# A change to a kernel

A Trainium2 kernel in raw Bass. Each change is traced through the code before it is run; then its result is given, and at the end why.

## The reference

~~~python
import numpy as np
import jax
import jax.numpy as jnp
def _softmax(x, axis=-1):
    return jax.nn.softmax(x, axis=axis)
def _gelu(x):
    return jax.nn.gelu(x, approximate=True)
def _silu(x):
    return jax.nn.silu(x)
def _sigmoid(x):
    return jax.nn.sigmoid(x)
def _layernorm(x, axis=-1, eps=1e-05):
    m = jnp.mean(x, axis=axis, keepdims=True)
    v = jnp.var(x, axis=axis, keepdims=True)
    return (x - m) / jnp.sqrt(v + eps)
def _scatter_add(tgt, idx, src, axis=0):
    return tgt.at[idx].add(src)
def _segment_sum(src, seg, n):
    return jax.ops.segment_sum(src, seg, n)
kernel_name = 'mk_rec_standalone_d1_rec_r8_f1486a'
def setup_inputs(seed: int=0):
    np.random.seed(seed)
    _w = jnp.asarray
    def _rec_inputs():
        import jax
        import jax.numpy as jnp
        _rk = jax.random.key(seed)
        r_feature = -0.0002422 + 0.999987 * jax.random.normal(jax.random.fold_in(_rk, 1), (2048, 200, 64), jnp.float32)
        return r_feature
    r_feature = _rec_inputs()
    def _L0_rec_setup():
        import jax, jax.numpy as jnp
        import numpy as np
        B, F, E = (256, 200, 64)
        key = jax.random.key(seed)
        k1, k2 = jax.random.split(key)
        feature = jax.random.normal(k1, (B, F, E), dtype=jnp.float32)
        weight = 0.01 * jax.random.normal(k2, (F, E, E), dtype=jnp.float32)
        return {'feature': feature, 'weight': weight}
    _L0_rec_all = _L0_rec_setup()
    _L0_rec_in = {k: v for k, v in _L0_rec_all.items() if k in ('weight',)}
    del _L0_rec_all
    return {'r_feature': r_feature, 'L0_rec_weight': _L0_rec_in['weight']}
def reference(r_feature, L0_rec_weight):
    import jax
    import jax.numpy as jnp
    def _L0_rec_ref(feature, weight):
        import jax, jax.numpy as jnp
        import numpy as np
        B, F, E = (256, 200, 64)
        bilinear = jnp.einsum('bie,ied->bid', feature, weight)
        out = jnp.einsum('bid,bjd->bij', bilinear, feature)
        return out
    y = _L0_rec_ref(r_feature, L0_rec_weight)
    return y
_drawn_inputs = setup_inputs
def setup_inputs(seed=0):
    import zlib
    import numpy as np
    out = dict(_drawn_inputs(seed))
    spreads = {}
    factors = {}
    for name, (base, spread) in spreads.items():
        noise = np.random.default_rng([zlib.crc32(name.encode()), seed]).standard_normal(out[name].shape)
        drawn = base * np.exp(spread * noise) if base else spread * noise
        out[name] = jnp.asarray(drawn.astype(out[name].dtype))
    for name, factor in factors.items():
        out[name] = (out[name] * factor).astype(out[name].dtype)
    return out
~~~

## The kernel

This version passes the check below.

~~~python
from contextlib import ExitStack
import concourse.bass as bass
from concourse import mybir
from concourse.alu_op_type import AluOpType as ALU
F32 = mybir.dt.float32
def feature_interaction(nc, feature, weight, out):
    B, F, E = feature.shape
    NB = 128
    BLOCKS = B // NB
    FH = F // 2
    C = 4
    R = 4
    LINES = FH // C
    GROUPS = [8] * (FH // 8) + [FH % 8]
    NG = len(GROUPS)
    QUADS = NB // R
    PB = 2
    SETS_B = NB // PB
    XSLOTS = 2
    TILES = 4
    OSLOTS = 12
    WSLOTS = 3
    REST = 4
    FA = FH // 16 * 16
    BUNDLES = [range(2 * v, 2 * v + 2) for v in range(NG // 2 - 1)] + [range(NG // 2 * 2 - 2, NG)]
    NV = len(BUNDLES)
    XPAIRS = max(sum(GROUPS[u] for u in bundle) for bundle in BUNDLES)
    assert 2 * E == 128 and B % NB == 0 and FH % 8 == C and R == 2 * PB
    assert PB * F <= 512 and OSLOTS % REST == 0 and SETS_B % REST == 0
    feature_v = feature.rearrange("b f e -> b (f e)")
    weight_v = weight.rearrange("(m h) e d -> h e m d", h=2)
    out_v = out.rearrange("b (m h) j -> m b (h j)", h=2)
    transposed_at = {3: 0, 10: 1, 19: 2, 29: 3, 40: 4, 50: 5}
    weighed_at = {10: 0, 19: 1, 29: 2, 40: 3, 50: 4, 59: 5}
    assert sorted(transposed_at.values()) == sorted(weighed_at.values()) == list(range(NV))
    assert all(s // 2 + WSLOTS - 1 >= min(2 * BUNDLES[v][-1] + 1, LINES - 1) for s, v in transposed_at.items())
    assert all(PB * (s + 1) >= min(8 * BUNDLES[v][-1] + 8, FH) for s, v in weighed_at.items())
    uses = []
    for u in BUNDLES[0]:
        uses.append(("transposes", u))
    for v in range(NV):
        if v + 1 < NV:
            uses += [("transposes", u) for u in BUNDLES[v + 1]]
        uses += [("bilinear", u) for u in BUNDLES[v]]
    for n in range(BLOCKS):
        for s in range(SETS_B):
            uses.append(("scores", n * SETS_B + s))
            if n + 1 < BLOCKS and s in transposed_at:
                uses += [("transposes", (n + 1) * NG + u) for u in BUNDLES[transposed_at[s]]]
            if n + 1 < BLOCKS and s in weighed_at:
                uses += [("bilinear", (n + 1) * NG + u) for u in BUNDLES[weighed_at[s]]]
    turn = {use: k for k, use in enumerate(uses)}
    ctx = ExitStack()
    with ctx:
        def sbuf(name, shape):
            return ctx.enter_context(nc.sbuf_tensor(name, shape, F32))
        def sem(name):
            return ctx.enter_context(nc.semaphore(name))
        w = sbuf("w", [128, FH, E])
        ident = sbuf("ident", [128, 128])
        x = sbuf("x", [128, XSLOTS, 2 * E * XPAIRS])
        xt = sbuf("xt", [128, QUADS, QUADS, C, R])
        bl = sbuf("bl", [128, NB, NB])
        win = sbuf("win", [128, WSLOTS, R, F + 1])
        staging = sbuf("staging", [FH, OSLOTS, PB, 2, F])
        ps = [ctx.enter_context(nc.psum_tensor(f"ps{q}", [128, 2, 512], F32)) for q in range(TILES)]
        w_loaded = [sem(f"w_loaded{i}") for i in range(NG)]
        x_loaded = [sem(f"x_loaded{i}") for i in range(XSLOTS)]
        ident_zero = sem("ident_zero")
        ident_ready = sem("ident_ready")
        transposed = sem("transposed")
        xt_stored = sem("xt_stored")
        bilinear_done = sem("bilinear_done")
        bl_stored = sem("bl_stored")
        own_filled = sem("own_filled")
        win_filled = sem("win_filled")
        scores_done = sem("scores_done")
        staged_act = sem("staged_act")
        staged_dve = sem("staged_dve")
        out_written = [sem(f"out_written{i}") for i in range(OSLOTS)]
        rest_written = [sem(f"rest_written{i}") for i in range(OSLOTS // REST)]
        block = ctx.enter_context(nc.Block())
        def tile_of(what, at):
            return ps[turn[what, at] % TILES]
        def transpose_tile(n, u):
            cells = tile_of("transposes", n * NG + u)[:].rearrange("p l (k c r) -> p l k c r", c=C, r=R)
            return cells[:, 0:GROUPS[u] // C]
        def bilinear_tile(n, u):
            return tile_of("bilinear", n * NG + u)
        def line_of_xt(n, t):
            return xt[:, t, :, :, :] if n % 2 == 0 else xt[:, :, t, :, :]
        def group_of_xt(n, u):
            lines = slice(2 * u, 2 * u + GROUPS[u] // C)
            if n % 2 == 0:
                return xt[:, lines].rearrange("p l k c r -> p k l (c r)")
            return xt[:, :, lines].rearrange("p k l c r -> p k l (c r)")
        def quad_of_xt(n, k):
            return xt[:, 0:LINES, k, :, :] if n % 2 == 0 else xt[:, k, 0:LINES, :, :]
        def group_of_bl(n, u):
            if n % 2 == 0:
                return bl[:, 8 * u:8 * u + GROUPS[u], :]
            return bl[:, :, 8 * u:8 * u + GROUPS[u]]
        def row_of_bl(n, b):
            return bl[:, b, 0:FH] if n % 2 else bl[:, 0:FH, b]
        def staged_by_dve(s):
            return s % 3 == 2
        def wait_staged(engine, s):
            by_dve = (s + 1) // 3
            if staged_by_dve(s):
                engine.wait_ge(staged_dve, by_dve)
            else:
                engine.wait_ge(staged_act, s + 1 - by_dve)
        def wait_tile(engine, what, at):
            k = turn[what, at] - TILES
            if k < 0:
                return
            before, then = uses[k]
            if before == "transposes":
                engine.wait_ge(xt_stored, then + 1)
            elif before == "bilinear":
                engine.wait_ge(bl_stored, then + 1)
            else:
                wait_staged(engine, then)
        @block.sync
        def _(sp):
            def load_x(at):
                n, v = at // NV, at % NV
                if at >= XSLOTS:
                    before = at - XSLOTS
                    sp.wait_ge(transposed, before // NV * NG + BUNDLES[before % NV][-1] + 1)
                first, size = 16 * E * BUNDLES[v][0], 2 * E * sum(GROUPS[u] for u in BUNDLES[v])
                sp.dma_start(x[:, at % XSLOTS, 0:size],
                             feature_v[n * NB:(n + 1) * NB, first:first + size]
                             ).then_inc(x_loaded[at % XSLOTS], 16)
            def load_w(u):
                ms = slice(8 * u, 8 * u + GROUPS[u])
                for h in range(2):
                    sp.dma_start(w[64 * h:64 * h + 64, ms, :], weight_v[h, :, ms, :]).then_inc(w_loaded[u], 16)
            def store(s):
                slot = s % OSLOTS
                wait_staged(sp, s)
                sp.dma_start(out_v[0:FA, PB * s:PB * (s + 1), :], staging[0:FA, slot]
                             ).then_inc(out_written[slot], 16)
            for v in range(NV + XSLOTS):
                load_x(v)
                if v < NV:
                    for u in BUNDLES[v]:
                        load_w(u)
            for n in range(BLOCKS):
                for s in range(SETS_B):
                    store(n * SETS_B + s)
                    if s - 2 in transposed_at:
                        at = (n + 1) * NV + transposed_at[s - 2] + XSLOTS
                        if at < BLOCKS * NV:
                            load_x(at)
            for slot in range(OSLOTS):
                uses = (BLOCKS * SETS_B - slot + OSLOTS - 1) // OSLOTS
                sp.wait_ge(out_written[slot], 16 * uses)
                if slot % REST == REST - 1:
                    sp.wait_ge(rest_written[slot // REST], 16 * uses)
        @block.gpsimd
        def _(pool):
            nc.gpsimd.memset(ident[:], 0.0).then_inc(ident_zero, 1)
            pool.wait_ge(ident_zero, 1)
            nc.gpsimd.affine_select(out=ident[:], in_=ident[:], compare_op=ALU.not_equal, fill=1.0,
                                    base=0, pattern=[[-1, 128]], channel_multiplier=1
                                    ).then_inc(ident_ready, 1)
            def store_rest(s):
                slot, first = s % OSLOTS, s - REST + 1
                for t in range(first, s + 1):
                    wait_staged(pool, t)
                nc.gpsimd.dma_start(out_v[FA:FH, PB * first:PB * (s + 1), :],
                                    staging[FA:FH, slot - REST + 1:slot + 1].rearrange("p s b h j -> p (s b) (h j)")
                                    ).then_inc(rest_written[slot // REST], 16)
            for s in range(REST - 1, BLOCKS * SETS_B, REST):
                store_rest(s)
        @block.tensor
        def _(pe):
            def transposes(n, u):
                v = min(u // 2, NV - 1)
                at = n * NV + v
                if u == BUNDLES[v][0]:
                    pe.wait_ge(x_loaded[at % XSLOTS], 16 * (at // XSLOTS + 1))
                wait_tile(pe, "transposes", n * NG + u)
                for c in range(GROUPS[u]):
                    m = 8 * (u - BUNDLES[v][0]) + c
                    last = nc.tensor.transpose(transpose_tile(n, u)[:, c // C, :, c % C, :],
                                               x[:, at % XSLOTS, 2 * E * m:2 * E * (m + 1)], ident[:])
                last.then_inc(transposed, 1)
            def bilinear(n, u):
                pe.wait_ge(xt_stored, n * NG + u + 1)
                if n == 0:
                    pe.wait_ge(w_loaded[u], 32)
                wait_tile(pe, "bilinear", n * NG + u)
                for c in range(GROUPS[u]):
                    m = 8 * u + c
                    for h in range(2):
                        last = nc.tensor.matmul(bilinear_tile(n, u)[64 * h:64 * h + 64, c // 4, NB * (c % 4):NB * (c % 4 + 1)],
                                                w[64 * h:64 * h + 64, m, :],
                                                line_of_xt(n, m // C)[64 * h:64 * h + 64, :, m % C, :],
                                                start=True, stop=True)
                last.then_inc(bilinear_done, 1)
            def scores(n, k, i):
                s = n * SETS_B + 2 * k + i
                if k == 0 and i == 0:
                    pe.wait_ge(bl_stored, (n + 1) * NG)
                if i == 0:
                    pe.wait_ge(win_filled, n * QUADS + k + 1)
                tile = tile_of("scores", s)
                wait_tile(pe, "scores", s)
                for b in range(PB):
                    for h in range(2):
                        last = nc.tensor.matmul(tile[0:FH, h, F * b:F * (b + 1)],
                                                row_of_bl(n, R * k + PB * i + b)[64 * h:64 * h + 64],
                                                win[64 * h:64 * h + 64, (n * QUADS + k) % WSLOTS, PB * i + b,
                                                    1 - h:1 - h + F],
                                                start=True, stop=True)
                last.then_inc(scores_done, 1)
            pe.wait_ge(ident_ready, 1)
            for u in BUNDLES[0]:
                transposes(0, u)
            for v in range(NV):
                if v + 1 < NV:
                    for u in BUNDLES[v + 1]:
                        transposes(0, u)
                for u in BUNDLES[v]:
                    bilinear(0, u)
            for n in range(BLOCKS):
                for s in range(SETS_B):
                    scores(n, s // 2, s % 2)
                    if n + 1 < BLOCKS and s in transposed_at:
                        for u in BUNDLES[transposed_at[s]]:
                            transposes(n + 1, u)
                    if n + 1 < BLOCKS and s in weighed_at:
                        for u in BUNDLES[weighed_at[s]]:
                            bilinear(n + 1, u)
        def stage(engine, copy, staged, s):
            slot = s % OSLOTS
            engine.wait_ge(scores_done, s + 1)
            used = s // OSLOTS
            if used:
                engine.wait_ge(out_written[slot], 16 * used)
                engine.wait_ge(rest_written[slot // REST], 16 * used)
            copy(staging[:, slot, :, :, :].rearrange("p b h j -> p h b j"),
                 tile_of("scores", s)[0:FH, :, 0:PB * F].rearrange("p h (b j) -> p h b j", j=F)
                 ).then_inc(staged, 1)
        @block.scalar
        def _(act):
            def store_xt(n, u):
                act.wait_ge(transposed, n * NG + u + 1)
                lines = GROUPS[u] // C
                if n:
                    act.wait_ge(bilinear_done, n * NG)
                    act.wait_ge(own_filled, (n - 1) * QUADS + 2 * u + lines)
                nc.scalar.copy(group_of_xt(n, u), transpose_tile(n, u).rearrange("p l k c r -> p k l (c r)")
                               ).then_inc(xt_stored, 1)
            def store_bl(n, u):
                act.wait_ge(bilinear_done, n * NG + u + 1)
                if n:
                    act.wait_ge(scores_done, (n - 1) * SETS_B + 4 * u + GROUPS[u] // 2)
                cells = "p (c b) -> p c b" if n % 2 == 0 else "p (c b) -> p b c"
                weighed = bilinear_tile(n, u)[:].rearrange("p a c -> p (a c)")[:, 0:NB * GROUPS[u]]
                nc.scalar.copy(group_of_bl(n, u), weighed.rearrange(cells, b=NB)).then_inc(bl_stored, 1)
            for u in BUNDLES[0]:
                store_xt(0, u)
            for v in range(NV):
                if v + 1 < NV:
                    for u in BUNDLES[v + 1]:
                        store_xt(0, u)
                for u in BUNDLES[v]:
                    store_bl(0, u)
            for n in range(BLOCKS):
                for s in range(SETS_B):
                    if not staged_by_dve(n * SETS_B + s):
                        stage(act, nc.scalar.copy, staged_act, n * SETS_B + s)
                    if n + 1 < BLOCKS and s in transposed_at:
                        for u in BUNDLES[transposed_at[s]]:
                            store_xt(n + 1, u)
                    if n + 1 < BLOCKS and s in weighed_at:
                        for u in BUNDLES[weighed_at[s]]:
                            store_bl(n + 1, u)
        @block.vector
        def _(dve):
            def fill_own(q):
                n, k = q // QUADS, q % QUADS
                if k == 0:
                    dve.wait_ge(xt_stored, (n + 1) * NG)
                if q >= WSLOTS:
                    dve.wait_ge(scores_done, 2 * (q - WSLOTS) + 2)
                nc.vector.tensor_copy(win[:, q % WSLOTS, :, 1:F + 1:2].rearrange("p r (g c) -> p r g c", c=C),
                                      quad_of_xt(n, k).rearrange("p g c r -> p r g c")
                                      ).then_inc(own_filled, 1)
            def fill_other(q):
                dve.wait_ge(own_filled, q + 1)
                slot = q % WSLOTS
                nc.vector.tensor_copy(win[64:128, slot, :, 0:F:2], win[0:64, slot, :, 1:F + 1:2])
                nc.vector.tensor_copy(win[0:64, slot, :, 2:F + 1:2], win[64:128, slot, :, 1:F + 1:2]
                                      ).then_inc(win_filled, 1)
            LAST = BLOCKS * QUADS
            for q in range(WSLOTS - 1):
                fill_own(q)
                if q:
                    fill_other(q - 1)
            for q in range(LAST):
                if q + WSLOTS - 1 < LAST:
                    fill_own(q + WSLOTS - 1)
                if q + WSLOTS - 2 < LAST:
                    fill_other(q + WSLOTS - 2)
                for s in (2 * q, 2 * q + 1):
                    if staged_by_dve(s):
                        stage(dve, nc.vector.tensor_copy, staged_dve, s)
def kernel(r_feature, L0_rec_weight):
    import numpy as np
    import concourse.bacc as bacc
    from concourse.bass_utils import run_bass_kernel_spmd
    nc = bacc.Bacc("TRN2", target_bir_lowering=False, num_devices=1, dynamic_dma_scratch_size=2048)
    feature = np.ascontiguousarray(r_feature)
    weight = np.ascontiguousarray(L0_rec_weight)
    B, F, _ = feature.shape
    feature_dram = nc.dram_tensor("feature_dram", feature.shape, F32, kind="ExternalInput").ap()
    weight_dram = nc.dram_tensor("weight_dram", weight.shape, F32, kind="ExternalInput").ap()
    out_dram = nc.dram_tensor("out_dram", (B, F, F), F32, kind="ExternalOutput").ap()
    feature_interaction(nc, feature_dram, weight_dram, out_dram)
    done = run_bass_kernel_spmd(nc, [{"feature_dram": feature, "weight_dram": weight}], core_ids=[0])
    return done.results[0]["out_dram"]
~~~

## The check

Each version is built for the chip and then run in the instruction-level simulator with its race detector on. The run must end, and the outputs must be finite and agree with the reference within bounds. A version can fail by a data race, a semaphore race, a deadlock, NaN or inf, wrong values, a read of memory that it has not written, or a refusal by the build. The simulator fills memory that was never written with NaN and refuses most reads of bytes that still belong to an earlier tile. The race detector takes semaphore waits and drains, with what follows from them, as order. Queue order serves between TensorE's matmuls and transposes, except in the row-tile case below; on another engine it does not order a compute instruction's write after an earlier compute instruction's read, whatever the distance. It also counts as data races, when nothing orders them, two engines on one PSUM bank and 32-partition quadrant, reads included; two matmuls from different row tiles of one tiling mode into one bank and quadrant; and two Pool instructions in which different Q7 cores both read or both write the same 16 partitions, the cores being counted from each operand's start partition. A wait on an engine's compute instruction covers its earlier compute instructions. Most reads of SBUF or PSUM bytes last written under another tensor's name are refused, padding included.

## Change 1, to the kernel above

~~~diff
--- before.py
+++ after.py
@@ -18,23 +18,24 @@
     SETS_B = NB // PB
     XSLOTS = 2
     TILES = 4
-    OSLOTS = 12
+    OSLOTS = 16
     WSLOTS = 3
-    REST = 4
     FA = FH // 16 * 16
-    BUNDLES = [range(2 * v, 2 * v + 2) for v in range(NG // 2 - 1)] + [range(NG // 2 * 2 - 2, NG)]
+    APART = 4
+    TOP = FA + APART * (FH - FA - 1) + 1
+    REST = 16 // PB
+    BUNDLES = [range(2 * v, min(2 * v + 2, NG)) for v in range((NG + 1) // 2)]
     NV = len(BUNDLES)
-    XPAIRS = max(sum(GROUPS[u] for u in bundle) for bundle in BUNDLES)
     assert 2 * E == 128 and B % NB == 0 and FH % 8 == C and R == 2 * PB
-    assert PB * F <= 512 and OSLOTS % REST == 0 and SETS_B % REST == 0
+    assert PB * F <= 512 and OSLOTS % REST == 0 and SETS_B % REST == 0 and TOP <= NB
     feature_v = feature.rearrange("b f e -> b (f e)")
     weight_v = weight.rearrange("(m h) e d -> h e m d", h=2)
     out_v = out.rearrange("b (m h) j -> m b (h j)", h=2)
-    transposed_at = {3: 0, 10: 1, 19: 2, 29: 3, 40: 4, 50: 5}
-    weighed_at = {10: 0, 19: 1, 29: 2, 40: 3, 50: 4, 59: 5}
+    transposed_at = {3: 0, 10: 1, 19: 2, 28: 3, 37: 4, 46: 5, 54: 6}
+    weighed_at = {10: 0, 19: 1, 28: 2, 37: 3, 46: 4, 54: 5, 59: 6}
     assert sorted(transposed_at.values()) == sorted(weighed_at.values()) == list(range(NV))
     assert all(s // 2 + WSLOTS - 1 >= min(2 * BUNDLES[v][-1] + 1, LINES - 1) for s, v in transposed_at.items())
-    assert all(PB * (s + 1) >= min(8 * BUNDLES[v][-1] + 8, FH) for s, v in weighed_at.items())
+    assert all(PB * (s + 1) >= (8 * BUNDLES[v][-1] + 8 if v + 1 < NV else TOP) for s, v in weighed_at.items())
     uses = []
     for u in BUNDLES[0]:
         uses.append(("transposes", u))
@@ -58,11 +59,11 @@
             return ctx.enter_context(nc.semaphore(name))
         w = sbuf("w", [128, FH, E])
         ident = sbuf("ident", [128, 128])
-        x = sbuf("x", [128, XSLOTS, 2 * E * XPAIRS])
+        x = sbuf("x", [128, XSLOTS, 16 * E])
         xt = sbuf("xt", [128, QUADS, QUADS, C, R])
         bl = sbuf("bl", [128, NB, NB])
         win = sbuf("win", [128, WSLOTS, R, F + 1])
-        staging = sbuf("staging", [FH, OSLOTS, PB, 2, F])
+        staging = sbuf("staging", [TOP, OSLOTS, PB, 2, F])
         ps = [ctx.enter_context(nc.psum_tensor(f"ps{q}", [128, 2, 512], F32)) for q in range(TILES)]
         w_loaded = [sem(f"w_loaded{i}") for i in range(NG)]
         x_loaded = [sem(f"x_loaded{i}") for i in range(XSLOTS)]
@@ -79,6 +80,7 @@
         staged_dve = sem("staged_dve")
         out_written = [sem(f"out_written{i}") for i in range(OSLOTS)]
         rest_written = [sem(f"rest_written{i}") for i in range(OSLOTS // REST)]
+        margin_zero = sem("margin_zero")
         block = ctx.enter_context(nc.Block())
         def tile_of(what, at):
             return ps[turn[what, at] % TILES]
@@ -97,11 +99,10 @@
         def quad_of_xt(n, k):
             return xt[:, 0:LINES, k, :, :] if n % 2 == 0 else xt[:, k, 0:LINES, :, :]
         def group_of_bl(n, u):
-            if n % 2 == 0:
-                return bl[:, 8 * u:8 * u + GROUPS[u], :]
-            return bl[:, :, 8 * u:8 * u + GROUPS[u]]
+            places = slice(8 * u, 8 * u + GROUPS[u]) if 8 * u < FA else slice(FA, TOP, APART)
+            return bl[:, places, :] if n % 2 == 0 else bl[:, :, places]
         def row_of_bl(n, b):
-            return bl[:, b, 0:FH] if n % 2 else bl[:, 0:FH, b]
+            return bl[:, b, 0:TOP] if n % 2 else bl[:, 0:TOP, b]
         def staged_by_dve(s):
             return s % 3 == 2
         def wait_staged(engine, s):
@@ -124,13 +125,12 @@
         @block.sync
         def _(sp):
             def load_x(at):
-                n, v = at // NV, at % NV
+                n, u = at // NG, at % NG
                 if at >= XSLOTS:
-                    before = at - XSLOTS
-                    sp.wait_ge(transposed, before // NV * NG + BUNDLES[before % NV][-1] + 1)
-                first, size = 16 * E * BUNDLES[v][0], 2 * E * sum(GROUPS[u] for u in BUNDLES[v])
+                    sp.wait_ge(transposed, at - XSLOTS + 1)
+                size = 2 * E * GROUPS[u]
                 sp.dma_start(x[:, at % XSLOTS, 0:size],
-                             feature_v[n * NB:(n + 1) * NB, first:first + size]
+                             feature_v[n * NB:(n + 1) * NB, 16 * E * u:16 * E * u + size]
                              ).then_inc(x_loaded[at % XSLOTS], 16)
             def load_w(u):
                 ms = slice(8 * u, 8 * u + GROUPS[u])
@@ -141,23 +141,32 @@
                 wait_staged(sp, s)
                 sp.dma_start(out_v[0:FA, PB * s:PB * (s + 1), :], staging[0:FA, slot]
                              ).then_inc(out_written[slot], 16)
-            for v in range(NV + XSLOTS):
-                load_x(v)
-                if v < NV:
-                    for u in BUNDLES[v]:
-                        load_w(u)
+            def store_rest(s):
+                first = s - REST + 1
+                half = slice(first % OSLOTS, first % OSLOTS + REST)
+                for i in range(FH - FA):
+                    p = FA + APART * i
+                    sp.dma_start(out_v[FA + i:FA + i + 1, PB * first:PB * (s + 1), :],
+                                 staging[p:p + 1, half].rearrange("p s b h j -> p (s b) (h j)")
+                                 ).then_inc(rest_written[first % OSLOTS // REST], 16)
+            for u in range(NG + XSLOTS):
+                load_x(u)
+                if u < NG:
+                    load_w(u)
             for n in range(BLOCKS):
                 for s in range(SETS_B):
                     store(n * SETS_B + s)
-                    if s - 2 in transposed_at:
-                        at = (n + 1) * NV + transposed_at[s - 2] + XSLOTS
-                        if at < BLOCKS * NV:
-                            load_x(at)
+                    if s % REST == REST - 1:
+                        store_rest(n * SETS_B + s)
+                    if n + 1 < BLOCKS and s - 2 in transposed_at:
+                        for u in BUNDLES[transposed_at[s - 2]]:
+                            if (n + 1) * NG + u + XSLOTS < BLOCKS * NG:
+                                load_x((n + 1) * NG + u + XSLOTS)
             for slot in range(OSLOTS):
                 uses = (BLOCKS * SETS_B - slot + OSLOTS - 1) // OSLOTS
                 sp.wait_ge(out_written[slot], 16 * uses)
                 if slot % REST == REST - 1:
-                    sp.wait_ge(rest_written[slot // REST], 16 * uses)
+                    sp.wait_ge(rest_written[slot // REST], 16 * (FH - FA) * uses)
         @block.gpsimd
         def _(pool):
             nc.gpsimd.memset(ident[:], 0.0).then_inc(ident_zero, 1)
@@ -165,27 +174,15 @@
             nc.gpsimd.affine_select(out=ident[:], in_=ident[:], compare_op=ALU.not_equal, fill=1.0,
                                     base=0, pattern=[[-1, 128]], channel_multiplier=1
                                     ).then_inc(ident_ready, 1)
-            def store_rest(s):
-                slot, first = s % OSLOTS, s - REST + 1
-                for t in range(first, s + 1):
-                    wait_staged(pool, t)
-                nc.gpsimd.dma_start(out_v[FA:FH, PB * first:PB * (s + 1), :],
-                                    staging[FA:FH, slot - REST + 1:slot + 1].rearrange("p s b h j -> p (s b) (h j)")
-                                    ).then_inc(rest_written[slot // REST], 16)
-            for s in range(REST - 1, BLOCKS * SETS_B, REST):
-                store_rest(s)
         @block.tensor
         def _(pe):
             def transposes(n, u):
-                v = min(u // 2, NV - 1)
-                at = n * NV + v
-                if u == BUNDLES[v][0]:
-                    pe.wait_ge(x_loaded[at % XSLOTS], 16 * (at // XSLOTS + 1))
-                wait_tile(pe, "transposes", n * NG + u)
+                at = n * NG + u
+                pe.wait_ge(x_loaded[at % XSLOTS], 16 * (at // XSLOTS + 1))
+                wait_tile(pe, "transposes", at)
                 for c in range(GROUPS[u]):
-                    m = 8 * (u - BUNDLES[v][0]) + c
                     last = nc.tensor.transpose(transpose_tile(n, u)[:, c // C, :, c % C, :],
-                                               x[:, at % XSLOTS, 2 * E * m:2 * E * (m + 1)], ident[:])
+                                               x[:, at % XSLOTS, 2 * E * c:2 * E * (c + 1)], ident[:])
                 last.then_inc(transposed, 1)
             def bilinear(n, u):
                 pe.wait_ge(xt_stored, n * NG + u + 1)
@@ -210,7 +207,7 @@
                 wait_tile(pe, "scores", s)
                 for b in range(PB):
                     for h in range(2):
-                        last = nc.tensor.matmul(tile[0:FH, h, F * b:F * (b + 1)],
+                        last = nc.tensor.matmul(tile[0:TOP, h, F * b:F * (b + 1)],
                                                 row_of_bl(n, R * k + PB * i + b)[64 * h:64 * h + 64],
                                                 win[64 * h:64 * h + 64, (n * QUADS + k) % WSLOTS, PB * i + b,
                                                     1 - h:1 - h + F],
@@ -240,9 +237,9 @@
             used = s // OSLOTS
             if used:
                 engine.wait_ge(out_written[slot], 16 * used)
-                engine.wait_ge(rest_written[slot // REST], 16 * used)
+                engine.wait_ge(rest_written[slot // REST], 16 * (FH - FA) * used)
             copy(staging[:, slot, :, :, :].rearrange("p b h j -> p h b j"),
-                 tile_of("scores", s)[0:FH, :, 0:PB * F].rearrange("p h (b j) -> p h b j", j=F)
+                 tile_of("scores", s)[0:TOP, :, 0:PB * F].rearrange("p h (b j) -> p h b j", j=F)
                  ).then_inc(staged, 1)
         @block.scalar
         def _(act):
@@ -261,6 +258,7 @@
                 cells = "p (c b) -> p c b" if n % 2 == 0 else "p (c b) -> p b c"
                 weighed = bilinear_tile(n, u)[:].rearrange("p a c -> p (a c)")[:, 0:NB * GROUPS[u]]
                 nc.scalar.copy(group_of_bl(n, u), weighed.rearrange(cells, b=NB)).then_inc(bl_stored, 1)
+            act.wait_ge(margin_zero, 3)
             for u in BUNDLES[0]:
                 store_xt(0, u)
             for v in range(NV):
@@ -296,6 +294,9 @@
                 nc.vector.tensor_copy(win[64:128, slot, :, 0:F:2], win[0:64, slot, :, 1:F + 1:2])
                 nc.vector.tensor_copy(win[0:64, slot, :, 2:F + 1:2], win[64:128, slot, :, 1:F + 1:2]
                                       ).then_inc(win_filled, 1)
+            nc.vector.memset(bl[:, FA:TOP, :], 0.0).then_inc(margin_zero, 1)
+            nc.vector.memset(bl[:, 0:FA, FA:TOP], 0.0).then_inc(margin_zero, 1)
+            nc.vector.memset(bl[:, TOP:NB, FA:TOP], 0.0).then_inc(margin_zero, 1)
             LAST = BLOCKS * QUADS
             for q in range(WSLOTS - 1):
                 fill_own(q)
~~~

### Trace

1. The diff, hunk by hunk.
- Constants: OSLOTS 12→16, REST 4→8, APART 4, TOP. Bundles become seven; `transposed_at`, `weighed_at` and the asserts change.
- `x` shrinks to 16*E per slot, `staging` grows to [TOP, 16, 2, 2, 200], and semaphore `margin_zero` is new.
- `group_of_bl` and `row_of_bl` spread lines 96..99 of `bl` over places 96..108.
- SP: `load_x` goes per group, `store_rest` moves in from Pool as four DMAs, and the final waits change.
- PE: `transposes` waits per group, and score outputs cover 0:TOP.
- `stage`: the rest wait is scaled by FH-FA, and rows are 0:TOP.
- ACT waits for `margin_zero` 3; DVE issues three memsets of `bl`.

2. Numbers. B=2048, F=200, E=64, so BLOCKS=16, FH=100, LINES=25, NG=13, QUADS=32, SETS_B=64. FA=96, TOP=96+12+1=109, NV=7 (the last bundle is group 12 alone).
Transposed assert: 3≥3, 7≥7, 11≥11, 16≥15, 20≥19, 25≥23, 29≥24.
Weighed assert: 22≥16, 40≥32, 58≥48, 76≥64, 94≥80, 110≥96, 120≥109.
The others: 16%8=0, 64%8=0, 109≤128. XPAIRS has no reader left.

3. SBUF bytes per partition: w 25600, ident 512, x 2*1024*4=8192, xt 65536, bl 65536, win 9648, staging 16*800*4=51200. Sum 226224, plus 2048 scratch = 228272, against 229376. The old sum was 227760 with scratch. Growth is 512 and 1104 bytes remain; padding `win` to 9664 costs 16. It fits unless more than 1 KiB is reserved elsewhere, which no printed line shows. PSUM is still 4 tiles of 2 banks.

4. Where do lines 96..99 go? `slice(96, 109, 4)` gives 96, 100, 104, 108: four places for GROUPS[12]=4. The copy shapes are [128,4,128] for even n and [128,128,4] for odd n, matching `weighed`. Score column p of `bl` lands on PSUM partition p, so line 96+i sits on partition 96+4i, exactly `p = FA + APART * i` in `store_rest`.

5. Are the margin places (97..99, 101..103, 105..107) ever read unwritten? Block 0 reads `bl[:, 0:109, b]` for every b; `memset(bl[:, FA:TOP, :])` covers its margin rows. Block 1 reads `bl[:, b, 0:109]`, whose margin columns are as follows. For b<96 they were memset and then overwritten by block 0's finite results; for b 96..108 the first memset covers them; for b 109..127 the third one does. Later blocks find zeros or finite older products. Each margin value affects only its own output partition, and none of those partitions is stored.

6. Are the memsets ordered before the first users? ACT has `act.wait_ge(margin_zero, 3)` ahead of every store. All three increments come from DVE and the only wait is for the full total. PE reads `bl` after `bl_stored >= 13`, which follows ACT's wait. DVE waits for nothing before the memsets, so no cycle arises.

7. Does `store_bl` for group 12 overwrite places that scores still read? Its wait is `(n - 1) * SETS_B + 4 * u + GROUPS[u] // 2`, 50 sets into the previous block, covering batches 0..99. Places 100, 104 and 108 belong to batches read by sets 50, 52 and 54, so that wait alone is too short.
The line before it waits for `bilinear_done >= n*13+13`. PE issues bilinear 12 after scores of set 59. TensorE matmuls complete in program order, per the Trainium skill's "TensorE: Matmul & The Clock Gate", and the check lets a wait on an engine's compute instruction cover its earlier compute instructions. Thus batches up to 119 are read before the write.
For groups 0..11 the places are unchanged. For group 3, 16 sets cover batches 0..31. Margin reads at row or column b follow the same batch, so they finish with it.

8. x prefetch. The prologue loads at=0..14. Load 2 waits transposed 1, load 14 waits 13. PE runs T0 T1 T2 T3 B0 B1 T4 ..., T12 before B10. w0 and w1 precede load 2 on SP, and each later w follows a load whose wait is met by an earlier transpose.
In block n, SP loads after stores 5, 12, 21, 30, 39, 48, 56. Store 5 brings groups 2,3 of n+1 (waiting on T0,T1, issued by PE after set 3), needed at set 10. Store 48 brings 12 and the next block's 0, the latter waiting on T11 from set 46; T12 needs x at 54. Store 56 brings the next block's group 1, waiting on T12. For n=0 the first in-loop load is 15, contiguous with 14. The guard stops at 207.
Slot at%2 is reused only after `transposed >= at-1`, so PE has passed its `x_loaded` wait and finished reading. Group 12 loads 512 elements and reads c=0..3, exactly those.

9. Rest stores. For s=7, first=0, slots 0..7, semaphore 0; for s=15, slots 8..15, semaphore 1; for s=23, semaphore 0 again. SP has already waited for each set's staging through `store(s)`, so ACT's and DVE's shares are both covered.
Each use adds 4*16=64. Stage 16 waits 64 and stage 32 waits 128. "DMA: Bandwidth & Descriptors" warns that a shared semaphore can reach a count by mixed completions; here 64 is the total of all four DMAs, and the next four are issued only once sets 16..23 are staged, after their own waits for 64. Final: slot 7 has (1024-7+15)//16=64 uses, so 4096, as posted.
Shapes are [1,16,400] on both sides, and out rows 96+i are disjoint from 0:FA.
Could a half still be read while it is refilled? `stage` waits for both `out_written` and `rest_written`.

10. Margin partitions of `staging` are rewritten by stage s+16, perhaps on the other engine. The chain staged → SP wait → store → `out_written` → stage wait orders them.

11. Deadlock over tiles. Around set 10 the order is s7..s10, T2, T3, B0, B1, s11: B1 waits staged 10, s11 waits the copy of T2. ACT stages 10 before `store_xt`, which needs own_filled up to quad 7, filled by DVE at iteration 5 with scores_done 10. The late move of T12 to set 54 matters for DVE's `fill_own` of the next block, at iteration 30, which waits for all 13 copies. T12's copy needs own_filled 25, from iteration 22; PE and ACT get there without iteration 30. B12 at 59 needs that copy and a tile freed by staging of earlier sets. No cycle.

12. Legality: score matmuls have K=64, M=109, N=200, and 109 touches the same four quadrants as 100. The h=0 and h=1 row tiles keep separate banks. DMA from one partition at 96, 100, 104 or 108 is plain HWDGE. The memsets are SBUF fp32.

13. Weighing: no race, stale read or cycle follows. The riskiest new access is group 12's write to places 100..108, closed by `act.wait_ge(bilinear_done, n * NG + u + 1)` with bilinear 12 behind set 59. What remains is the SBUF margin of about 1 KiB. The forecast is a pass.

Verdict before the run: it passes the check (chance of passing: 88 in 100).

### Result

The version passed the check. It also gave the right result on a Trainium2 chip.

## Why change 1 passed

A near version read memory that it had not written, or went out of bounds:

~~~text
RuntimeError: Attempt to read data for sbuf tensor bl (id: 10) accessed memory that's partially uninitialized
~~~

From that version to this one:

~~~diff
--- before.py
+++ after.py
@@ -259,5 +259,5 @@
                 weighed = bilinear_tile(n, u)[:].rearrange("p a c -> p (a c)")[:, 0:NB * GROUPS[u]]
                 nc.scalar.copy(group_of_bl(n, u), weighed.rearrange(cells, b=NB)).then_inc(bl_stored, 1)
-            act.wait_ge(margin_zero, 2)
+            act.wait_ge(margin_zero, 3)
             for u in BUNDLES[0]:
                 store_xt(0, u)
@@ -297,4 +297,5 @@
             nc.vector.memset(bl[:, FA:TOP, :], 0.0).then_inc(margin_zero, 1)
             nc.vector.memset(bl[:, 0:FA, FA:TOP], 0.0).then_inc(margin_zero, 1)
+            nc.vector.memset(bl[:, TOP:NB, FA:TOP], 0.0).then_inc(margin_zero, 1)
             LAST = BLOCKS * QUADS
             for q in range(WSLOTS - 1):
~~~

The easiest place to break is the padding that `row_of_bl` now reads: it takes `0:TOP`, with TOP = 109, while `group_of_bl` writes only places 96, 100, 104 and 108 past FA. Nine places (97..99, 101..103, 105..107) belong to no line.

Block 0 reads them as rows, which `memset(bl[:, FA:TOP, :], 0.0)` fills. Block 1 reads `bl[:, b, 0:TOP]`, where they are columns. Its `store_bl` skips them, and block 0's stores fill every column only of rows 0..95 and of the four places. Rows 109..127 get neither those stores nor the first two memsets. Only `memset(bl[:, TOP:NB, FA:TOP], 0.0)` writes their nine padding columns, 19 x 9 cells per partition, before block 1's scores read them. `act.wait_ge(margin_zero, 3)` orders it before ACT's stores, and PE follows through `bl_stored`.

The near version lacks that memset and waits for 2. Its message names `bl` as "partially uninitialized"; the access is likely block 1's first score operand with b = 109. The deciding rule comes from the check: memory never written may as a rule not be read. By the code, those columns reach only output partitions that no DMA stores, so wrong stored values on a chip look unlikely; the near version was not run there.

The trace in hindsight. The forecast was right. Step 5 decided it: it split the odd block's rows into b < 96, 96..108 and 109..127 and gave the last range to the third memset, exactly the line the near version lacks. Step 6 closed its ordering. The pass settles the doubt of step 3, whether 228272 bytes with scratch fit under 229376; the padding of `win` there was a guess. It also agrees with step 7, where 50 sets alone are too few and bilinear 12 behind set 59 protects places 100, 104 and 108, and with step 11's finding of no cycle.

To carry over. When used lines are spaced apart in a buffer whose layout alternates between blocks, and the operand also spans the gaps, list for each layout the gap cells read and name the write that first fills each range of them.
